# A change to a kernel

A Trainium2 kernel in raw Bass. Each change is traced through the code before it is run; then its result is given, and at the end why.

## The inputs

From the reference program:

~~~python
kernel_name = 'mk_perceiver_d1_seqx_r4_73dd31'
~~~

The reference program's inputs, by name, type and shape:

~~~text
x: float32 [1, 128, 512]
ctx_2048: float32 [1, 12544, 512]
mask_BxS2_ff1: float32 [1, 12544]
L0_xattn_Wq: float32 [512, 512]
L0_xattn_bq: float32 [512]
L0_xattn_Wk: float32 [512, 512]
L0_xattn_bk: float32 [512]
L0_xattn_Wv: float32 [512, 512]
L0_xattn_bv: float32 [512]
L0_xattn_Wqf: float32 [64, 32]
L0_xattn_Wkf: float32 [64, 32]
L0_xattn_Wo: float32 [512, 512]
L0_xattn_bo: float32 [512]
L0_attn_w_qkv: float32 [1536, 512]
L0_attn_w_swiglu: float32 [4096, 512]
L0_attn_w_out: float32 [512, 2048]
L0_ffn_w_router: float32 [2, 512]
L0_ffn_w_fc: float32 [2, 2048, 512]
L0_ffn_w_proj: float32 [2, 512, 2048]
~~~

## The kernel

This version passes the check below. Parts that the changes do not touch are left out, as marked.

~~~python
import concourse.bass as bass
from concourse import mybir
from contextlib import ExitStack
P = 128
D = 512
KC = D // P
NH = 16
HD = D // NH
FD = 64
NF = NH * FD
S_CTX = 12544
HALF = 256
CHUNK = 2 * HALF
TILES = CHUNK // P
NH_CTX = S_CTX // HALF
LAST = NH_CTX // 2
LAST_TILES = NH_CTX % 2 * (HALF // P)
NT = S_CTX // P
GRP = P // HD
GF = GRP * FD
NPAIR = NF // P
PAIR = 2 * HD
JOBS = 4
DFF = 2048
LN_EPS = 1e-5
RMS_EPS = 1.1920929e-07
DEN_EPS = 1e-8
CUM_EPS = 1e-6
SWI_HALF = KC * DFF
QKV_AT, SWI_AT = 0, KC * 3 * D
EARLY = SWI_AT + SWI_HALF
PIECE = 1024
NPIECE = EARLY // PIECE
STAGE = EARLY - 8 * PIECE
def perceiver_kernel(nc, x_in, ctx_in, mask_in, wq_in, bq_in, wk_in, bk_in, wv_in, bv_in, bdq_in, bdk_in,
                     bo_in, wo_in, early_in, swib_in, wout_in, wr_in, fc_in, proj_in, ident_in, tri_in, out):
    f32, f32r = mybir.dt.float32, mybir.dt.float32r
    ALU, ACT, AX = mybir.AluOpType, mybir.ActivationFunctionType, mybir.AxisListType
    ctx = ExitStack()
    with ctx:
        def sb(name, shape, dt=f32, where=ctx):
            return where.enter_context(nc.sbuf_tensor(name, shape, dt))
        def sem(name):
            return ctx.enter_context(nc.semaphore(name))
        early = sb("early", [P, EARLY])
        x_sb = sb("x_sb", [P, D])
        ident = sb("ident", [P, P])
# ... lines 48 to 50 left out
        ksum_acc = sb("ksum_acc", [P, NF])
# ... lines 52 to 61 left out
        wk_hi = sb("wk_hi", [P, KC, KC, P], f32r, phase)
        wk_lo = sb("wk_lo", [P, KC, KC, P], f32r, phase)
        ctx_raw = sb("ctx_raw", [P, KC, HALF], f32, phase)
        ctx_hi = sb("ctx_hi", [P, 2, KC, CHUNK], f32r, phase)
        ctx_lo = sb("ctx_lo", [P, 2, KC, CHUNK], f32r, phase)
        wv_hi = sb("wv_hi", [P, KC, D], f32r, phase)
# ... lines 68 to 101 left out
        fc1 = swi_b[:, :].rearrange("p (k n) -> p k n", k=KC)
        def staged(at, n):
            return early[:, STAGE + at:STAGE + at + n]
        wq = staged(0, KC * D).rearrange("p (k n) -> p k n", k=KC)
        wk_raw = staged(KC * D, KC * D).rearrange("p (m k n) -> p m k n", m=KC, k=KC)
        ctx_raw_b = early[:, 0:KC * HALF].rearrange("p (k t) -> p k t", k=KC)
        wv_raw = staged(2 * KC * D, KC * D).rearrange("p (k n) -> p k n", k=KC)
        z0 = staged(3 * KC * D, D)
        z0_T = staged(3 * KC * D + D, D).rearrange("p (k t) -> p k t", k=KC)
# ... lines 111 to 113 left out
        def bank(name):
            return ctx.enter_context(nc.psum_tensor(name, [P, 512], f32))
        k_bank = bank("k_bank")
        v_bank = bank("v_bank")
        f_ps = [bank("f_ps0"), bank("f_ps1")]
        kv_ps = ctx.enter_context(nc.psum_tensor("kv_ps", [P, NPAIR, 2, P], f32))
        kv_bank = [kv_ps[:, 2 * b:2 * b + 2, :, :].rearrange("p a b c -> p (a b c)") for b in range(4)]
        k_first = [k_bank, v_bank, kv_bank[2], kv_bank[3]]
        k_ps, v_ps = [k_bank[:, :], v_bank[:, :]], [kv_bank[1], kv_bank[2]]
        turn_ps = [kv_bank[3], f_ps[1]]
        o_ps = [v_bank[:, 0:D // 2], kv_bank[1][:, 0:D // 2]]
        half_ps = [kv_bank[0][:, 0:D // 2], kv_bank[3][:, 0:D // 2]]
        num_ps, den_ps = kv_bank[0], v_bank
        x_loaded = sem("x_loaded")
        ident_loaded = sem("ident_loaded")
        wk_loaded = [sem("wk_loaded0"), sem("wk_loaded1")]
        bdk_loaded = sem("bdk_loaded")
        bias_loaded = sem("bias_loaded")
        wq_loaded = sem("wq_loaded")
        wv_loaded = sem("wv_loaded")
        mask_loaded = sem("mask_loaded")
        ctx_loaded = sem("ctx_loaded")
        ctxb_loaded = sem("ctxb_loaded")
        early_loaded = sem("early_loaded")
        tail_small_loaded = sem("tail_small_loaded")
# ... lines 139 to 151 left out
        rms_ready = sem("rms_ready")
        wk_hi_ready = sem("wk_hi_ready")
        wk_lo_ready = sem("wk_lo_ready")
        bd_hi_ready = sem("bd_hi_ready")
        bd_lo_ready = sem("bd_lo_ready")
        wv_hi_ready = sem("wv_hi_ready")
        wv_lo_ready = sem("wv_lo_ready")
        z0_ready = sem("z0_ready")
        z0T_done = sem("z0T_done")
        z0T_ready = sem("z0T_ready")
        q_done = sem("q_done")
        q_ready = sem("q_ready")
        qf_done = sem("qf_done")
        qf_ready = sem("qf_ready")
        ctx_hi_ready = sem("ctx_hi_ready")
        ctx_lo_ready = sem("ctx_lo_ready")
        ctx0_lo_ready = sem("ctx0_lo_ready")
        k_done = sem("k_done")
        k_hi_ready = sem("k_hi_ready")
        k_lo_ready = sem("k_lo_ready")
        v_done = sem("v_done")
        v_hi_ready = sem("v_hi_ready")
        v_lo_ready = sem("v_lo_ready")
        f_done = sem("f_done")
        fb_ready = sem("fb_ready")
        fsum_ready = sem("fsum_ready")
# ... lines 178 to 206 left out
        hidT_done = sem("hidT_done")
        hidT_ready = sem("hidT_ready")
        down_done = sem("down_done")
        logit_done = sem("logit_done")
        logit_neg_ready = sem("logit_neg_ready")
        expl_ready = sem("expl_ready")
        fc_done = sem("fc_done")
        fc_half_ready = sem("fc_half_ready")
        out_ready = sem("out_ready")
        block = ctx.enter_context(nc.Block())
        @block.sync
        def _(sp):
            for b in range(2):
                ms = slice(2 * b, 2 * b + 2)
                sp.dma_start(wk_raw[:, ms, :, :], wk_in[:, ms, :, :]).then_inc(wk_loaded[b], 16)
                if b == 0:
                    sp.dma_start(ctx_raw[:, :, :], ctx_in[0, :, :, :]).then_inc(ctx_loaded, 16)
                    sp.dma_start(ctx_raw_b, ctx_in[1, :, :, :]).then_inc(ctxb_loaded, 16)
            sp.dma_start(wv_raw, wv_in).then_inc(wv_loaded, 16)
            sp.dma_start(x_sb[:, :], x_in).then_inc(x_loaded, 16)
            sp.dma_start(ident[:, :], ident_in).then_inc(ident_loaded, 16)
            sp.dma_start(wq, wq_in).then_inc(wq_loaded, 16)
            def load_half(h):
                sp.wait_ge(ctx_lo_ready, 2 * h - 2)
                sp.dma_start(ctx_raw[:, :, :], ctx_in[h, :, :, :]).then_inc(ctx_loaded, 16)
            sp.wait_ge(ctx0_lo_ready, 2)
            load_half(2)
            load_half(3)
            sp.wait_ge(wv_lo_ready, 2)
            sp.wait_ge(bd_lo_ready, 1)
            sp.wait_ge(qf_done, 2)
            with sp.Fori(4, 4 + NPIECE) as h:
                load_half(h)
                sp.dma_start(early[:, bass.ds((h - 4) * PIECE, PIECE)], early_in[h - 4, :, :])\
                  .then_inc(early_loaded, 16)
            with sp.Fori(4 + NPIECE, NH_CTX) as h:
                load_half(h)
            sp.wait_ge(k_done, KC * (LAST + 1))
            sp.dma_start(bv[:, :], bv_in).then_inc(tail_small_loaded, 16)
            sp.dma_start(bo[:, :], bo_in).then_inc(tail_small_loaded, 16)
            sp.dma_start(tri[:, :], tri_in).then_inc(tail_small_loaded, 16)
            sp.dma_start(w_router[:, :, :], wr_in).then_inc(tail_small_loaded, 16)
            sp.wait_ge(kv_done, NT + 1)
            sp.wait_ge(ksumT_done, 1)
            sp.dma_start(w_o[:, :, :], wo_in).then_inc(wo_loaded, 16)
            sp.dma_start(swi_b[:, :], swib_in).then_inc(swib_loaded, 16)
            sp.dma_start(w_out[:, :, :], wout_in).then_inc(wout_loaded, 16)
            sp.dma_start(fc0[:, :, :], fc_in[0, :, :, :]).then_inc(fc0_loaded, 16)
            sp.wait_ge(u_done, 2)
            sp.dma_start(proj0, proj_in[0, :, :, :]).then_inc(proj0_loaded, 16)
            sp.wait_ge(u_done, 4)
            sp.dma_start(fc1, fc_in[1, :, :, :]).then_inc(fc1_loaded, 16)
            sp.wait_ge(down_done, 2)
            sp.dma_start(w_out[:, :, :], proj_in[1, :, :, :]).then_inc(proj1_loaded, 16)
            for b in range(2):
                cols = slice(b * D // 2, (b + 1) * D // 2)
                sp.wait_ge(out_ready, b + 1)
                sp.dma_start(out[0, :, cols], hid[:, 0, cols]).then_inc(out_stored, 16)
            sp.wait_ge(out_stored, 32)
        @block.gpsimd
        def _(pool):
            pool.memset(half[:, :], -0.5).then_inc(consts_set, 1)
            pool.memset(ones[:, :], 1.0).then_inc(consts_set, 1)
            pool.memset(ksum_acc[:, :], 0.0).then_inc(consts_set, 1)
            def rstd(n, col, m):
                pool.wait_ge(var_ready, n)
                pool.tensor_tensor(stat[:, col:col + m], stat[:, col:col + m],
                                   half[:, 0:1].to_broadcast([P, m]), ALU.pow).then_inc(rstd_ready, 1)
            def split_ctx_low(g, s, t):
                pool.wait_ge(ctx_hi_ready, g - 1)
                cols = slice(t * P, (t + 1) * P)
                pool.tensor_tensor(ctx_lo[:, s, :, cols], ctx_raw[:, :, t % 2 * P:(t % 2 + 1) * P],
                                   ctx_hi[:, s, :, cols].bitcast(f32), ALU.subtract).then_inc(ctx_lo_ready, 1)
            def add_features(n, t, first=False):
                pool.wait_ge(kf_ready, n + 1)
                pool.wait_ge(consts_set, 3) if first else pool.wait_ge(ksum_added, n)
                pool.tensor_tensor(ksum_acc[:, :].rearrange("p (j f) -> p j f", f=P),
                                   ksum_acc[:, :].rearrange("p (j f) -> p j f", f=P), kf[:, t % 2, :, :], ALU.add)\
                    .then_inc(ksum_added, 1)
            def period(c, s, splits=TILES):
                n = TILES * c
                for t in range(TILES):
                    if t < splits:
                        split_ctx_low(n + 2 * TILES + t, s, t)
                    add_features(n + t, t)
            for b in range(2):
                pool.wait_ge(ctx_hi_ready, b + 1)
                cols = slice(b * HALF, (b + 1) * HALF)
                pool.tensor_tensor(ctx_lo[:, 0, KC - 1, cols], (ctx_raw, ctx_raw_b)[b][:, KC - 1, :],
                                   ctx_hi[:, 0, KC - 1, cols].bitcast(f32), ALU.subtract).then_inc(ctx_lo_ready, 1)
            pool.wait_ge(consts_set, 3)
            rstd(1, 8, 1)
            pool.wait_ge(wv_hi_ready, 1)
            pool.tensor_tensor(wv_lo[:, KC // 2:KC, :], wv_raw[:, KC // 2:KC, :],
                               wv_hi[:, KC // 2:KC, :].bitcast(f32), ALU.subtract).then_inc(wv_lo_ready, 1)
            for t in range(TILES):
                split_ctx_low(TILES + t, 1, t)
            for t in range(TILES):
                split_ctx_low(2 * TILES + t, 0, t)
                add_features(t, t, first=t == 0)
            with pool.Fori(1, LAST - 3, 2) as c:
                period(c, 1)
                period(c + 1, 0)
            period(LAST - 3, 1)
            period(LAST - 2, 0, splits=LAST_TILES)
            period(LAST - 1, 1, splits=0)
            pool.wait_ge(k_done, KC * (LAST + 1))
            pool.memset(kv_k[:, :, :], 0.0).then_inc(kv_zero, 1)
            pool.memset(ksum_k[:, :, :], 0.0).then_inc(kv_zero, 1)
            pool.wait_ge(tail_small_loaded, 16 * 4)
            pool.wait_ge(den_left, 1)
            pool.tensor_tensor(att[:, :].rearrange("p (h e) -> p h e", h=NH),
                               bv[:, :].rearrange("p (h e) -> p h e", h=NH),
                               den[:, :].unsqueeze(2).to_broadcast([P, NH, HD]), ALU.mult).then_inc(bv_den_ready, 1)
            rstd(2, 8, 2)
            for i in range(2):
                pool.wait_ge(squares_ready, i + 1)
                pool.tensor_tensor(stat[:, 10 + i:11 + i], stat[:, 10 + i:11 + i], rms_eps[:, :], ALU.add)\
                    .then_inc(square_eps, 1)
                pool.wait_ge(square_eps, i + 1)
                pool.tensor_tensor(stat[:, 10 + i:11 + i], stat[:, 10 + i:11 + i], half[:, 0:1], ALU.pow)\
                    .then_inc(rms_ready, 1)
            rstd(3, 8, 1)
        @block.scalar
        def _(act):
            act.wait_ge(consts_set, 1)
            act.activation(stat[:, 31:32], half[:, :], ACT.Copy)
            act.dma_start(bias_cols[:, 0:KC], bq_in).then_inc(bias_loaded, 16)
            act.dma_start(bias_cols[:, KC:2 * KC], bk_in).then_inc(bias_loaded, 16)
            act.dma_start(bdk, bdk_in).then_inc(bdk_loaded, 16)
            act.dma_start(bdq, bdq_in).then_inc(wq_loaded, 16)
            act.dma_start(mask[:, :], mask_in).then_inc(mask_loaded, 16)
            def split_ctx_high(h, s, t):
                act.wait_ge(ctx_loaded, 16 * h)
                act.activation(ctx_hi[:, s, :, t * P:(t + 1) * P], ctx_raw[:, :, t % 2 * P:(t % 2 + 1) * P], ACT.Copy)\
                   .then_inc(ctx_hi_ready, 1)
            def keys_high(c, s, m, src, n):
                act.wait_ge(k_done, KC * c + m + 1)
                for h in range(2):
                    rows = slice(PAIR * h, PAIR * (h + 1))
                    act.activation(keys_2[rows, s, 2 * m + h, 0:n], src[rows, 0:n], ACT.Identity,
                                   bias=bias_cols[rows, KC + m:KC + m + 1]).then_inc(k_hi_ready, 1)
            def values_high(n, t, first, bank=v_bank):
                act.wait_ge(v_done, n + 1)
                if not first:
                    act.wait_ge(kv_done, n - 1)
                act.activation(v_2[:, t % 2, :, 0, :], bank[:, :].rearrange("p (j e) -> p j e", e=PAIR),
                               ACT.Copy).then_inc(v_hi_ready, 1)
            def features_share(n, i, first):
                job = JOBS * n + i
                act.wait_ge(f_done, job + 1)
                if not (first and i < 2):
                    act.wait_ge(fsum_ready, job - 1)
                act.activation(fb[:, i % 2, :, :], f_ps[i % 2][:, :].rearrange("p (j x f) -> p j x f", j=2, x=2)
                               [:, :, 1, :], ACT.Copy).then_inc(fb_ready, 1)
            def features_high(n, t):
                act.wait_ge(kf_ready, n + 1)
                act.activation(kf_2[:, t % 2, :, 0, :], kf[:, t % 2, :, :], ACT.Copy).then_inc(kf_hi_ready, 1)
            def features_high_last(b):
                act.wait_ge(kf_ready, NT + b)
                js = slice(b * NPAIR // 2, (b + 1) * NPAIR // 2)
                act.activation(kf_2[:, 1, js, 0, :], kf[:, 1, js, :], ACT.Copy).then_inc(kf_hi_ready, 1)
            def tile(n, t, first=False, keys=(), splits=()):
                features_share(n, 0, first and t == 0)
                if not (first and t == 0):
                    features_high(n - 1, t - 1)
                features_share(n, 1, first and t == 0)
                values_high(n, t, first)
                for x in splits:
                    split_ctx_high(*x)
                features_share(n, 2, False)
                features_share(n, 3, False)
                for k in keys:
                    keys_high(*k)
            def tile_last(n, t):
                features_share(n, 0, False)
                features_high(n - 1, t - 1)
                for i in (1, 2):
                    features_share(n, i, False)
                values_high(n, t, False, k_bank if t else v_bank)
                features_share(n, 3, False)
            def period(c, s, splits=TILES, keys=CHUNK):
                n = TILES * c
                for t in range(TILES):
                    tile(n + t, t, keys=((c + 1, 1 - s, t, k_bank, keys),),
                         splits=((2 * c + 4 + t // 2, s, t),) if t < splits else ())
            def split_wk_high(b):
                ms = slice(2 * b, 2 * b + 2)
                act.wait_ge(wk_loaded[b], 16)
                act.activation(wk_hi[:, ms, :, :], wk_raw[:, ms, :, :], ACT.Copy).then_inc(wk_hi_ready, 1)
            split_wk_high(0)
            act.wait_ge(ctx_loaded, 16)
            act.activation(ctx_hi[:, 0, :, 0:HALF], ctx_raw[:, :, :], ACT.Copy).then_inc(ctx_hi_ready, 1)
            act.wait_ge(ctxb_loaded, 16)
            act.activation(ctx_hi[:, 0, :, HALF:CHUNK], ctx_raw_b, ACT.Copy).then_inc(ctx_hi_ready, 1)
            split_wk_high(1)
            act.wait_ge(bdk_loaded, 16)
            act.activation(bd[:, 0, :], bdk, ACT.Copy).then_inc(bd_hi_ready, 1)
            act.wait_ge(wv_loaded, 16)
            act.activation(wv_hi[:, :, :], wv_raw, ACT.Copy).then_inc(wv_hi_ready, 1)
            act.wait_ge(bias_loaded, 32)
            for m in range(KC):
                keys_high(0, 0, m, k_first[m], CHUNK)
                split_ctx_high(2 + m // 2, 1, m)
            for t in range(TILES):
                tile(t, t, first=t < 2, keys=((1, 1, t, k_bank, CHUNK),), splits=((4 + t // 2, 0, t),))
            with act.Fori(1, LAST - 3, 2) as c:
                period(c, 1)
                period(c + 1, 0)
            period(LAST - 3, 1)
            period(LAST - 2, 0, splits=LAST_TILES)
            period(LAST - 1, 1, splits=0, keys=HALF)
            for t in range(LAST_TILES):
                tile_last(NT - LAST_TILES + t, t)
# ... lines 421 to 424 left out
            for h in range(2):
                rows, cols = slice(FD * h, FD * (h + 1)), slice(HD * h, HD * (h + 1))
                last = act.activation(ksum_k[rows, :, cols],
                                      v_bank[rows, :].rearrange("p (j e) -> p j e", e=PAIR)[:, :, cols], ACT.Copy)
# ... lines 429 to 455 left out
            for n in range(2 * DFF // D):
                act.wait_ge(fc_done, n + 1)
                if n >= 2:
                    act.wait_ge(hid_ready, DFF // D + n - 1)
                act.activation(gate[:, n % 2, :], k_ps[n % 2], ACT.Copy, scale=0.5)\
                   .then_inc(fc_half_ready, 1)
        @block.tensor
        def _(pe):
            def three(out_ps, st_hi, st_lo, mv_hi, mv_lo, start, stop, **kw):
                pe.matmul(out_ps, st_lo, mv_hi, start=start, stop=False, **kw)
                pe.matmul(out_ps, st_hi, mv_lo, start=False, stop=False, **kw)
                return pe.matmul(out_ps, st_hi, mv_hi, start=False, stop=stop, **kw)
            def keys_0(m, b):
                cols = slice(b * HALF, (b + 1) * HALF)
                for k in range(KC):
                    last = three(k_first[m][:, cols], wk_hi[:, m, k, :], wk_lo[:, m, k, :], ctx_hi[:, 0, k, cols],
                                 ctx_lo[:, 0, k, cols], k == 0, k == KC - 1)
                if b == 1:
                    last.then_inc(k_done, 1)
            def keys(c, s, m, jobs, n=CHUNK):
                pe.wait_ge(ctx_lo_ready, TILES * c + n // P - 2)
                pe.wait_ge(k_lo_ready, 2 * (KC * c + m))
                for k in range(KC):
                    last = three(k_bank[:, 0:n], wk_hi[:, m, k, :], wk_lo[:, m, k, :],
                                 ctx_hi[:, s, k, 0:n], ctx_lo[:, s, k, 0:n], k == 0, k == KC - 1)
                    if k == KC - 1:
                        last.then_inc(k_done, 1)
                    if k % 2 == 0:
                        feature_job(*jobs[k // 2])
            def value_step(n, s, t, k, bank=v_bank):
                last = three(bank[:, :], ctx_hi[:, s, k, t * P:(t + 1) * P], ctx_lo[:, s, k, t * P:(t + 1) * P],
                             wv_hi[:, k, :], wv_lo[:, k, :], k == 0, k == KC - 1)
                if k == KC - 1:
                    last.then_inc(v_done, 1)
            def values(n, s, t, jobs):
                pe.wait_ge(v_lo_ready, n)
                for k in range(KC):
                    value_step(n, s, t, k)
                    if k % 2 == 0:
                        feature_job(*jobs[k // 2])
            def values_last(n, s, t, jobs):
                pe.wait_ge(v_lo_ready, n - t)
                if t == 1:
                    pe.wait_ge(k_lo_ready, 2 * KC * (LAST + 1))
                for k in range(KC):
                    value_step(n, s, t, k, k_bank if t else v_bank)
                    feature_job(*jobs[k])
                    if t == 1 and k in (1, 2):
                        if k == 1:
                            pe.wait_ge(v_lo_ready, NT - 1)
                            pe.wait_ge(ksum_added, NT - LAST_TILES)
                        feature_sums(0, k - 1)
            def values_0(jobs):
# ... lines 509 to 521 left out
                value_step(0, 0, 0, 3)
            def feature_job(c, s, n, t, i, first=False):
                if t == 0:
                    pe.wait_ge(k_lo_ready, 2 * (KC * c + i + 1))
                if not (first and t == 0 and i < 2):
                    pe.wait_ge(fsum_ready, JOBS * n + i - 1)
                for j in (2 * i, 2 * i + 1):
                    last = pe.matmul(f_ps[i % 2][:, (j % 2) * 2 * P:(j % 2 + 1) * 2 * P],
                                     keys_2[:, s, j, t * P:(t + 1) * P], bd[:, :, :].rearrange("p x f -> p (x f)"),
                                     start=True, stop=True)
                last.then_inc(f_done, 1)
            def key_values(n, t, first=False):
                pe.wait_ge(v_lo_ready, n + 1)
                pe.wait_ge(kf_lo_ready, n + 1)
                for j in range(NPAIR):
                    last = key_value(j, t, first and j % 2 == 0, False)
                last.then_inc(kv_done, 1)
            def key_value(j, t, start, stop):
                return pe.matmul(kv_ps[:, j, :, :].rearrange("p x f -> p (x f)"),
                                 v_2[:, t % 2, j, :, :].rearrange("p x e -> p (x e)"),
                                 kf_2[:, t % 2, j, :, :].rearrange("p x f -> p (x f)"),
                                 start=start, stop=stop, skip_group_check=True)
            def feature_sums(part, b):
                for j in range(b * NPAIR // 2, (b + 1) * NPAIR // 2):
                    last = pe.matmul(v_bank[:, j * PAIR:(j + 1) * PAIR],
                                     kf[:, part - 1, j, :] if part else ksum_acc[:, j * P:(j + 1) * P], ones[:, :],
                                     start=part == 0 and j == 0, stop=part == LAST_TILES, skip_group_check=True)
                return last
            def period_0():
                for t in range(TILES):
# ... lines 552 to 560 left out
                    if t > 0:
                        key_values(t - 1, t + 1, first=t == 1)
            def period(c, s, n_keys=CHUNK):
                n = TILES * c
                for t in range(TILES):
                    jobs = [(c, s, n + t, t, i) for i in range(JOBS)]
                    values(n + t, s, t, jobs[0:2])
                    keys(c + 1, 1 - s, t, jobs[2:4], n_keys)
                    key_values(n + t - 1, t + 1)
            def period_last(c, s):
# ... lines 571 to 581 left out
                for b in range(2):
# ... lines 583 to 585 left out
                    last.then_inc(kv_done, 1)
            def keep_warm(n, by=None, of=None):
                for _ in range(n):
                    pe.matmul(k_bank[:, :], ident[:, :] if by is None else by, x_sb[:, :] if of is None else of,
                              start=True, stop=True)
            def transposes(ps, src):
                for k in range(KC):
                    last = pe.transpose(ps[:, k * P:(k + 1) * P], src[:, k * P:(k + 1) * P], ident[:, :])
                return last
            def rows(ps, act_t, w, at, start=True, stop=True, turned=0, n=D):
                for k in range(KC):
                    if turned and k % 2 == 0:
                        pe.wait_ge(actT_ready, 2 * turned - 1 + k // 2)
                    last = pe.matmul(ps, act_t[:, k, :], w[:, k, at:at + n], start=start and k == 0,
                                     stop=stop and k == KC - 1)
                return last
            pe.wait_ge(consts_set, 3)
            keep_warm(6, ksum_acc[:, 0:P], ksum_acc[:, 0:D])
            pe.wait_ge(wk_lo_ready, 1)
            for b in range(2):
                pe.wait_ge(ctx0_lo_ready, b + 1)
                pe.wait_ge(ctx_lo_ready, b + 1)
                keys_0(0, b)
                keys_0(1, b)
            pe.wait_ge(wk_lo_ready, 2)
            for m in (2, 3):
                for b in range(2):
                    keys_0(m, b)
                if m == 2:
                    pe.wait_ge(ident_loaded, 16)
                    pe.wait_ge(z0_ready, 2)
                    transposes(f_ps[0], z0).then_inc(z0T_done, 1)
            pe.wait_ge(z0T_ready, 1)
            pe.wait_ge(wq_loaded, 32)
            for m in range(KC):
                for k in range(KC):
                    last = pe.matmul(f_ps[1][:, m * P:(m + 1) * P], wq[:, k, m * P:(m + 1) * P],
                                     z0_T[:, k, :], start=k == 0, stop=k == KC - 1)
            last.then_inc(q_done, 1)
            pe.wait_ge(bd_lo_ready, 1)
# ... lines 626 to 651 left out
            last.then_inc(num_done, 1)
            def turn(n, src, ps):
                for b in range(2):
                    pe.wait_ge(act_ready, 2 * n - 1 + b)
                    for k in (0, 1):
                        last = pe.transpose(ps[b][:, k * P:(k + 1) * P], src[:, (2 * b + k) * P:(2 * b + k + 1) * P],
                                            ident[:, :])
                    last.then_inc(actT_done, 1)
# ... lines 660 to 669 left out
            for k in range(KC):
                last = pe.matmul(k_ps[0], act_T[:, k, :], w_qkv[:, k, 0:D], start=k == 0, stop=k == KC - 1)
                if k == 2:
                    pe.wait_ge(expk_ready, 1)
                    pe.matmul(f_ps[0][:, :], tri[:, :], wexp, start=True, stop=True).then_inc(cum_done, 1)
            last.then_inc(qkv_done, 1)
            rows(v_ps[0], act_T, w_qkv, 2 * D).then_inc(qkv_done, 1)
            pe.wait_ge(wval_ready, 1)
            pe.matmul(f_ps[1][:, :], tri[:, :], wval, start=True, stop=True).then_inc(cum_done, 1)
            turn(3, att, turn_ps)
            def hidden_turn(n):
                pe.wait_ge(hid_ready, n + 1)
                if n >= 2:
                    pe.wait_ge(hidT_ready, n - 1)
                transposes(f_ps[n % 2], hid[:, n % 2, :]).then_inc(hidT_done, 1)
            def hidden_down(n, w, at, first, last_one):
                pe.wait_ge(hidT_ready, n + 1)
                for b, k in ([(b, k) for b in range(2) for k in range(KC)] if last_one else
                             [(b, k) for k in range(KC) for b in range(2)]):
                    last = pe.matmul(half_ps[b], hid_T2[n % 2][:, k, :], w[:, at + k, b * D // 2:(b + 1) * D // 2],
                                     start=first and k == 0, stop=last_one and k == KC - 1)
                    if last_one and k == KC - 1:
                        last.then_inc(down_done, 1)
# ... lines 693 to 730 left out
                    hidden_down(nd + m, proj0 if m < nd else w_out, (m % nd) * KC, m == 0, n == 2 * nd + 1)
        @block.vector
        def _(dve):
            links = [0]
            def link(ins):
                links[0] += 1
                ins.then_inc(chain, 1)
                dve.wait_ge(chain, links[0])
            halves = [slice(0, D // 2), slice(D // 2, D)]
            def layer_norm(n, dst, src, ready):
                link(dve.bn_stats(stat[:, 0:6], src))
                link(dve.bn_aggr(stat[:, 6:8], stat[:, 0:6]))
                dve.tensor_scalar(stat[:, 8:9], stat[:, 7:8], LN_EPS, None, ALU.add).then_inc(var_ready, 1)
                dve.wait_ge(rstd_ready, n)
                for cols in halves:
                    dve.tensor_scalar(dst[:, cols], src[:, cols], stat[:, 6:7], stat[:, 8:9],
                                      ALU.subtract, ALU.mult).then_inc(ready, 1)
            def keys_low(c, s, m, src, n):
                for h in range(2):
                    dve.wait_ge(k_hi_ready, 2 * (KC * c + m) + h + 1)
                    rows, other = slice(PAIR * h, PAIR * (h + 1)), slice(PAIR * (1 - h), PAIR * (2 - h))
                    dve.scalar_tensor_tensor(
                        out=keys_2[other, s, 2 * m + h, 0:n], in0=src[rows, 0:n],
                        scalar=bias_cols[rows, KC + m:KC + m + 1],
                        in1=keys_2[rows, s, 2 * m + h, 0:n].bitcast(f32), op0=ALU.add, op1=ALU.subtract)\
                       .then_inc(k_lo_ready, 1)
            def values_low(n, t, bank=v_bank):
                dve.wait_ge(v_hi_ready, n + 1)
                dve.tensor_tensor(v_2[:, t % 2, :, 1, :], bank[:, :].rearrange("p (j e) -> p j e", e=PAIR),
                                  v_2[:, t % 2, :, 0, :].bitcast(f32), ALU.subtract).then_inc(v_lo_ready, 1)
            def features_sum(n, t, i, first):
                if i == 0 and not first:
                    dve.wait_ge(ksum_added, n - 1)
                    dve.wait_ge(kf_lo_ready, n - 1)
                dve.wait_ge(fb_ready, JOBS * n + i + 1)
                dve.tensor_tensor(kf[:, t % 2, 2 * i:2 * i + 2, :],
                                  f_ps[i % 2][:, :].rearrange("p (j x f) -> p j x f", j=2, x=2)[:, :, 0, :],
                                  fb[:, i % 2, :, :], ALU.add).then_inc(fsum_ready, 1)
            def masked_features(n, t):
                dve.wait_ge(fsum_ready, JOBS * n + JOBS)
                dve.tensor_scalar(kf[:, t % 2, :, :], kf[:, t % 2, :, :], 0.0, mask[:, bass.ds(n, 1)], ALU.max,
                                  ALU.mult)\
                   .then_inc(kf_ready, 1)
            def features_low(n, t):
                dve.wait_ge(kf_hi_ready, n + 1)
                dve.tensor_tensor(kf_2[:, t % 2, :, 1, :], kf[:, t % 2, :, :], kf_2[:, t % 2, :, 0, :].bitcast(f32),
                                  ALU.subtract)\
                   .then_inc(kf_lo_ready, 1)
            def features_low_last(b):
                js = slice(b * NPAIR // 2, (b + 1) * NPAIR // 2)
                dve.wait_ge(kf_hi_ready, NT + b)
                dve.tensor_tensor(kf_2[:, 1, js, 1, :], kf[:, 1, js, :], kf_2[:, 1, js, 0, :].bitcast(f32),
                                  ALU.subtract).then_inc(kf_lo_ready, 1)
            def masked_features_last(b):
                js = slice(b * NPAIR // 2, (b + 1) * NPAIR // 2)
                dve.tensor_scalar(kf[:, 1, js, :], kf[:, 1, js, :], 0.0, mask[:, NT - 1:NT], ALU.max, ALU.mult)\
                   .then_inc(kf_ready, 1)
            def tile(n, t, first=False, keys=()):
                features_sum(n, t, 0, first)
                if not (first and t == 0):
                    features_low(n - 1, t - 1)
                features_sum(n, t, 1, False)
                if first and t == 0:
                    queries_out()
                values_low(n, t)
                for i in range(2, JOBS):
                    features_sum(n, t, i, False)
                masked_features(n, t)
                for k in keys:
                    keys_low(*k)
            def tile_last(n, t):
                features_sum(n, t, 0, False)
                features_low(n - 1, t - 1)
                for i in (1, 2):
                    features_sum(n, t, i, False)
                values_low(n, t, k_bank if t else v_bank)
                features_sum(n, t, 3, False)
                if t < LAST_TILES - 1:
                    masked_features(n, t)
            def period(c, s, keys=CHUNK):
                n = TILES * c
                for t in range(TILES):
                    tile(n + t, t, keys=((c + 1, 1 - s, t, k_bank, keys),))
            def queries_out():
                for b in range(2):
                    dve.wait_ge(qf_done, b + 1)
                    dve.tensor_scalar(qf_T[:, 4 * b:4 * b + 4, :], kv_bank[b].rearrange("p (k t) -> p k t", k=4),
                                      0.0, None, ALU.max).then_inc(qf_ready, 1)
            def wk_low(b):
                ms = slice(2 * b, 2 * b + 2)
                dve.wait_ge(wk_hi_ready, b + 1)
                dve.tensor_tensor(wk_lo[:, ms, :, :], wk_raw[:, ms, :, :], wk_hi[:, ms, :, :].bitcast(f32),
                                  ALU.subtract).then_inc(wk_lo_ready, 1)
            def ctx0_low(b):
                cols = slice(b * HALF, (b + 1) * HALF)
                dve.wait_ge(ctx_hi_ready, b + 1)
                dve.tensor_tensor(ctx_lo[:, 0, 0:KC - 1, cols], (ctx_raw, ctx_raw_b)[b][:, 0:KC - 1, :],
                                  ctx_hi[:, 0, 0:KC - 1, cols].bitcast(f32), ALU.subtract).then_inc(ctx0_lo_ready, 1)
            wk_low(0)
            ctx0_low(0)
            ctx0_low(1)
            wk_low(1)
            dve.wait_ge(bd_hi_ready, 1)
            dve.tensor_tensor(bd[:, 1, :], bdk, bd[:, 0, :].bitcast(f32), ALU.subtract)\
               .then_inc(bd_lo_ready, 1)
            dve.wait_ge(x_loaded, 16)
            layer_norm(1, z0, x_sb[:, :], z0_ready)
            dve.wait_ge(wv_hi_ready, 1)
            dve.tensor_tensor(wv_lo[:, 0:KC // 2, :], wv_raw[:, 0:KC // 2, :],
                              wv_hi[:, 0:KC // 2, :].bitcast(f32), ALU.subtract).then_inc(wv_lo_ready, 1)
            dve.wait_ge(bias_loaded, 32)
            keys_low(0, 0, 0, k_first[0], CHUNK)
            keys_low(0, 0, 1, k_first[1], CHUNK)
            dve.wait_ge(z0T_done, 1)
            dve.tensor_copy(z0_T, f_ps[0][:, :].rearrange("p (k t) -> p k t", k=KC)).then_inc(z0T_ready, 1)
            keys_low(0, 0, 2, k_first[2], CHUNK)
            dve.wait_ge(q_done, 1)
            for m in range(KC):
                last = dve.tensor_scalar(q_T[:, m, :], f_ps[1][:, m * P:(m + 1) * P], bias_cols[:, m:m + 1],
                                         None, ALU.add)
            last.then_inc(q_ready, 1)
            keys_low(0, 0, 3, k_first[3], CHUNK)
            dve.wait_ge(mask_loaded, 16)
            for t in range(TILES):
                tile(t, t, first=t < 2, keys=((1, 1, t, k_bank, CHUNK),))
            with dve.Fori(1, LAST - 3, 2) as c:
                period(c, 1)
                period(c + 1, 0)
            period(LAST - 3, 1)
            period(LAST - 2, 0)
            period(LAST - 1, 1, keys=HALF)
            for t in range(LAST_TILES):
                tile_last(NT - LAST_TILES + t, t)
# ... lines 864 to 883 left out
            def by_head(a):
                return a.rearrange("p (h e) -> p h e", h=NH)
            def per_head(a):
                return a.unsqueeze(2).to_broadcast([P, NH, HD])
# ... lines 888 to 894 left out
            def turned(n):
                for b in range(2):
                    dve.wait_ge(actT_done, 2 * n - 1 + b)
                    dve.tensor_copy(act_T[:, 2 * b:2 * b + 2, :],
                                    turn_ps[b][:, 0:2 * P].rearrange("p (k t) -> p k t", k=2))\
                       .then_inc(actT_ready, 1)
            turned(1)
            link(dve.tensor_tensor(x1[:, :], x_sb[:, :], bo[:, :], ALU.add))
            def centered(done, n, ps):
                for b, cols in enumerate(halves):
                    dve.wait_ge(done, n + b)
                    link(dve.tensor_tensor(x1[:, cols], x1[:, cols], ps[b], ALU.add))
                    link(dve.bn_stats(moments[:, b, :], x1[:, cols]))
                link(dve.bn_aggr(stat[:, 6:8], moments[:, :, :].rearrange("p b s -> p (b s)")))
                for cols in halves:
                    dve.tensor_scalar(att[:, cols], x1[:, cols], stat[:, 6:7], None, ALU.subtract).then_inc(act_ready, 1)
            centered(o_done, 1, o_ps)
            dve.tensor_scalar(stat[:, 8:9], stat[:, 7:8], LN_EPS, None, ALU.add)
# ... lines 913 to 927 left out
            for cols in halves:
                dve.tensor_tensor(att[:, cols], f_ps[1][:, cols], rcum[:, cols], ALU.mult).then_inc(act_ready, 1)
            turned(3)
            def hidden_turned(n):
                dve.wait_ge(hidT_done, n + 1)
                dve.tensor_copy(hid_T2[n % 2][:, :, :], f_ps[n % 2][:, :].rearrange("p (k t) -> p k t", k=KC))\
                   .then_inc(hidT_ready, 1)
# ... lines 935 to 966 left out
            for b, cols in enumerate(halves):
                dve.wait_ge(down_done, 3 + b)
                dve.tensor_tensor(hid[:, 0, cols], x1[:, cols], half_ps[b], ALU.add).then_inc(out_ready, 1)
def kernel(**inputs):
    import numpy as np
# ... lines 972 to 974 left out
    def by_in(w):
        n_out, n_in = w.shape
        return w.T.reshape(n_in // P, P, n_out).transpose(1, 0, 2)
    def blocks(w, heads):
        b = np.zeros((HD * heads, FD * heads), w.dtype)
        for h in range(heads):
            b[HD * h:HD * (h + 1), FD * h:FD * (h + 1)] = w.T
        return b
# ... lines 983 to 986 left out
    arrays = {
# ... lines 988 to 997 left out
        "bdk": np.tile(blocks(a["L0_xattn_Wkf"], 2), (2, 1)),
# ... lines 999 to 1011 left out
    args = [nc.dram_tensor(k, v.shape, mybir.dt.from_np(v.dtype), kind="ExternalInput").ap()
            for k, v in arrays.items()]
    args.append(nc.dram_tensor("out_0", (1, P, D), mybir.dt.float32, kind="ExternalOutput").ap())
# ... lines 1015 to 1018 left out
~~~

## The check

Each version is built for the chip and then run in the instruction-level simulator with its race detector on. The run must end, and the outputs must be finite and agree with the reference within bounds. A version can fail by a data race, a semaphore race, a deadlock, NaN or inf, wrong values, a read of memory that it has not written, or a refusal by the build. The simulator fills memory that was never written with NaN and refuses most reads of bytes that still belong to an earlier tile.

## Change 1, to the kernel above

~~~diff
--- before.py
+++ after.py
@@ -126,7 +126,8 @@
         num_ps, den_ps = kv_bank[0], v_bank
         x_loaded = sem("x_loaded")
         ident_loaded = sem("ident_loaded")
-        wk_loaded = [sem("wk_loaded0"), sem("wk_loaded1")]
+        wk_loaded = [sem(f"wk_loaded{i}") for i in range(3)]
+        ctxa_loaded = [sem("ctxa_loaded0"), sem("ctxa_loaded1")]
         bdk_loaded = sem("bdk_loaded")
         bias_loaded = sem("bias_loaded")
         wq_loaded = sem("wq_loaded")
@@ -165,6 +166,8 @@
         qf_ready = sem("qf_ready")
         ctx_hi_ready = sem("ctx_hi_ready")
         ctx_lo_ready = sem("ctx_lo_ready")
+        ctx3_loaded = sem("ctx3_loaded")
+        ctx0_hi_ready = sem("ctx0_hi_ready")
         ctx0_lo_ready = sem("ctx0_lo_ready")
         k_done = sem("k_done")
         k_hi_ready = sem("k_hi_ready")
@@ -213,25 +216,32 @@
         fc_done = sem("fc_done")
         fc_half_ready = sem("fc_half_ready")
         out_ready = sem("out_ready")
+        wk_parts = [slice(0, 1), slice(1, 2), slice(2, 4)]
+        ctx0_parts = [(ctx_raw, slice(0, 2), 0), (ctx_raw, slice(2, 4), 0), (ctx_raw_b, slice(0, 2), HALF),
+                      (ctx_raw_b, slice(2, 4), HALF)]
         block = ctx.enter_context(nc.Block())
         @block.sync
         def _(sp):
+            def load_wk(i):
+                sp.dma_start(wk_raw[:, wk_parts[i], :, :], wk_in[:, wk_parts[i], :, :]).then_inc(wk_loaded[i], 16)
+            load_wk(0)
             for b in range(2):
-                ms = slice(2 * b, 2 * b + 2)
-                sp.dma_start(wk_raw[:, ms, :, :], wk_in[:, ms, :, :]).then_inc(wk_loaded[b], 16)
-                if b == 0:
-                    sp.dma_start(ctx_raw[:, :, :], ctx_in[0, :, :, :]).then_inc(ctx_loaded, 16)
-                    sp.dma_start(ctx_raw_b, ctx_in[1, :, :, :]).then_inc(ctxb_loaded, 16)
+                ks = ctx0_parts[b][1]
+                sp.dma_start(ctx_raw[:, ks, :], ctx_in[0, :, ks, :]).then_inc(ctxa_loaded[b], 16)
+            load_wk(1)
+            load_wk(2)
+            sp.dma_start(x_sb[:, :], x_in).then_inc(x_loaded, 16)
+            sp.dma_start(ctx_raw_b, ctx_in[1, :, :, :]).then_inc(ctxb_loaded, 16)
+            sp.dma_start(ident[:, :], ident_in).then_inc(ident_loaded, 16)
             sp.dma_start(wv_raw, wv_in).then_inc(wv_loaded, 16)
-            sp.dma_start(x_sb[:, :], x_in).then_inc(x_loaded, 16)
-            sp.dma_start(ident[:, :], ident_in).then_inc(ident_loaded, 16)
             sp.dma_start(wq, wq_in).then_inc(wq_loaded, 16)
             def load_half(h):
-                sp.wait_ge(ctx_lo_ready, 2 * h - 2)
+                sp.wait_ge(ctx_lo_ready, 2 * h - 4)
                 sp.dma_start(ctx_raw[:, :, :], ctx_in[h, :, :, :]).then_inc(ctx_loaded, 16)
             sp.wait_ge(ctx0_lo_ready, 2)
-            load_half(2)
-            load_half(3)
+            sp.dma_start(ctx_raw[:, :, :], ctx_in[2, :, :, :]).then_inc(ctx_loaded, 16)
+            sp.wait_ge(ctx0_lo_ready, 4)
+            sp.dma_start(ctx_raw_b, ctx_in[3, :, :, :]).then_inc(ctx3_loaded, 16)
             sp.wait_ge(wv_lo_ready, 2)
             sp.wait_ge(bd_lo_ready, 1)
             sp.wait_ge(qf_done, 2)
@@ -272,10 +282,10 @@
                 pool.wait_ge(var_ready, n)
                 pool.tensor_tensor(stat[:, col:col + m], stat[:, col:col + m],
                                    half[:, 0:1].to_broadcast([P, m]), ALU.pow).then_inc(rstd_ready, 1)
-            def split_ctx_low(g, s, t):
-                pool.wait_ge(ctx_hi_ready, g - 1)
+            def split_ctx_low(g, s, t, raw=ctx_raw):
+                pool.wait_ge(ctx_hi_ready, g - TILES + 1)
                 cols = slice(t * P, (t + 1) * P)
-                pool.tensor_tensor(ctx_lo[:, s, :, cols], ctx_raw[:, :, t % 2 * P:(t % 2 + 1) * P],
+                pool.tensor_tensor(ctx_lo[:, s, :, cols], raw[:, :, t % 2 * P:(t % 2 + 1) * P],
                                    ctx_hi[:, s, :, cols].bitcast(f32), ALU.subtract).then_inc(ctx_lo_ready, 1)
             def add_features(n, t, first=False):
                 pool.wait_ge(kf_ready, n + 1)
@@ -289,18 +299,13 @@
                     if t < splits:
                         split_ctx_low(n + 2 * TILES + t, s, t)
                     add_features(n + t, t)
-            for b in range(2):
-                pool.wait_ge(ctx_hi_ready, b + 1)
-                cols = slice(b * HALF, (b + 1) * HALF)
-                pool.tensor_tensor(ctx_lo[:, 0, KC - 1, cols], (ctx_raw, ctx_raw_b)[b][:, KC - 1, :],
-                                   ctx_hi[:, 0, KC - 1, cols].bitcast(f32), ALU.subtract).then_inc(ctx_lo_ready, 1)
             pool.wait_ge(consts_set, 3)
             rstd(1, 8, 1)
             pool.wait_ge(wv_hi_ready, 1)
             pool.tensor_tensor(wv_lo[:, KC // 2:KC, :], wv_raw[:, KC // 2:KC, :],
                                wv_hi[:, KC // 2:KC, :].bitcast(f32), ALU.subtract).then_inc(wv_lo_ready, 1)
             for t in range(TILES):
-                split_ctx_low(TILES + t, 1, t)
+                split_ctx_low(TILES + t, 1, t, (ctx_raw, ctx_raw_b)[t // 2])
             for t in range(TILES):
                 split_ctx_low(2 * TILES + t, 0, t)
                 add_features(t, t, first=t == 0)
@@ -337,8 +342,10 @@
             act.dma_start(bdq, bdq_in).then_inc(wq_loaded, 16)
             act.dma_start(mask[:, :], mask_in).then_inc(mask_loaded, 16)
             def split_ctx_high(h, s, t):
-                act.wait_ge(ctx_loaded, 16 * h)
-                act.activation(ctx_hi[:, s, :, t * P:(t + 1) * P], ctx_raw[:, :, t % 2 * P:(t % 2 + 1) * P], ACT.Copy)\
+                act.wait_ge(ctx_loaded, 16 * (h - 2))
+                split_tile_high(s, t)
+            def split_tile_high(s, t, raw=ctx_raw):
+                act.activation(ctx_hi[:, s, :, t * P:(t + 1) * P], raw[:, :, t % 2 * P:(t % 2 + 1) * P], ACT.Copy)\
                    .then_inc(ctx_hi_ready, 1)
             def keys_high(c, s, m, src, n):
                 act.wait_ge(k_done, KC * c + m + 1)
@@ -390,24 +397,36 @@
                 for t in range(TILES):
                     tile(n + t, t, keys=((c + 1, 1 - s, t, k_bank, keys),),
                          splits=((2 * c + 4 + t // 2, s, t),) if t < splits else ())
-            def split_wk_high(b):
-                ms = slice(2 * b, 2 * b + 2)
-                act.wait_ge(wk_loaded[b], 16)
-                act.activation(wk_hi[:, ms, :, :], wk_raw[:, ms, :, :], ACT.Copy).then_inc(wk_hi_ready, 1)
+            def split_wk_high(i):
+                act.wait_ge(wk_loaded[i], 16)
+                act.activation(wk_hi[:, wk_parts[i], :, :], wk_raw[:, wk_parts[i], :, :], ACT.Copy).then_inc(wk_hi_ready, 1)
+            def split_ctx0_high(i):
+                raw, ks, at = ctx0_parts[i]
+                act.activation(ctx_hi[:, 0, ks, at:at + HALF], raw[:, ks, :], ACT.Copy).then_inc(ctx0_hi_ready, 1)
             split_wk_high(0)
-            act.wait_ge(ctx_loaded, 16)
-            act.activation(ctx_hi[:, 0, :, 0:HALF], ctx_raw[:, :, :], ACT.Copy).then_inc(ctx_hi_ready, 1)
+            for i in range(2):
+                act.wait_ge(ctxa_loaded[i], 16)
+                split_ctx0_high(i)
+            split_wk_high(1)
+            split_wk_high(2)
             act.wait_ge(ctxb_loaded, 16)
-            act.activation(ctx_hi[:, 0, :, HALF:CHUNK], ctx_raw_b, ACT.Copy).then_inc(ctx_hi_ready, 1)
-            split_wk_high(1)
+            split_ctx0_high(2)
+            split_ctx0_high(3)
             act.wait_ge(bdk_loaded, 16)
             act.activation(bd[:, 0, :], bdk, ACT.Copy).then_inc(bd_hi_ready, 1)
-            act.wait_ge(wv_loaded, 16)
-            act.activation(wv_hi[:, :, :], wv_raw, ACT.Copy).then_inc(wv_hi_ready, 1)
             act.wait_ge(bias_loaded, 32)
             for m in range(KC):
                 keys_high(0, 0, m, k_first[m], CHUNK)
-                split_ctx_high(2 + m // 2, 1, m)
+                if m == 0:
+                    act.wait_ge(wv_loaded, 16)
+                    act.activation(wv_hi[:, :, :], wv_raw, ACT.Copy).then_inc(wv_hi_ready, 1)
+                if m == 1:
+                    act.wait_ge(ctx_loaded, 16)
+                    for t in (0, 1):
+                        split_tile_high(1, t)
+            act.wait_ge(ctx3_loaded, 16)
+            for t in (2, 3):
+                split_tile_high(1, t, ctx_raw_b)
             for t in range(TILES):
                 tile(t, t, first=t < 2, keys=((1, 1, t, k_bank, CHUNK),), splits=((4 + t // 2, 0, t),))
             with act.Fori(1, LAST - 3, 2) as c:
@@ -465,15 +484,17 @@
                 pe.matmul(out_ps, st_lo, mv_hi, start=start, stop=False, **kw)
                 pe.matmul(out_ps, st_hi, mv_lo, start=False, stop=False, **kw)
                 return pe.matmul(out_ps, st_hi, mv_hi, start=False, stop=stop, **kw)
-            def keys_0(m, b):
+            def keys_0(m, b, first=False):
                 cols = slice(b * HALF, (b + 1) * HALF)
                 for k in range(KC):
+                    if first and k % 2 == 0:
+                        pe.wait_ge(ctx0_lo_ready, 2 * b + k // 2 + 1)
                     last = three(k_first[m][:, cols], wk_hi[:, m, k, :], wk_lo[:, m, k, :], ctx_hi[:, 0, k, cols],
                                  ctx_lo[:, 0, k, cols], k == 0, k == KC - 1)
                 if b == 1:
                     last.then_inc(k_done, 1)
             def keys(c, s, m, jobs, n=CHUNK):
-                pe.wait_ge(ctx_lo_ready, TILES * c + n // P - 2)
+                pe.wait_ge(ctx_lo_ready, TILES * (c - 1) + n // P)
                 pe.wait_ge(k_lo_ready, 2 * (KC * c + m))
                 for k in range(KC):
                     last = three(k_bank[:, 0:n], wk_hi[:, m, k, :], wk_lo[:, m, k, :],
@@ -600,18 +621,14 @@
                                      stop=stop and k == KC - 1)
                 return last
             pe.wait_ge(consts_set, 3)
-            keep_warm(6, ksum_acc[:, 0:P], ksum_acc[:, 0:D])
-            pe.wait_ge(wk_lo_ready, 1)
-            for b in range(2):
-                pe.wait_ge(ctx0_lo_ready, b + 1)
-                pe.wait_ge(ctx_lo_ready, b + 1)
-                keys_0(0, b)
-                keys_0(1, b)
-            pe.wait_ge(wk_lo_ready, 2)
-            for m in (2, 3):
-                for b in range(2):
-                    keys_0(m, b)
-                if m == 2:
+            keep_warm(3, ksum_acc[:, 0:P], ksum_acc[:, 0:D])
+            for m in range(KC):
+                if m < 3:
+                    pe.wait_ge(wk_lo_ready, m + 1)
+                keys_0(m, 0, m == 0)
+            for m in range(KC):
+                keys_0(m, 1, m == 0)
+                if m == 0:
                     pe.wait_ge(ident_loaded, 16)
                     pe.wait_ge(z0_ready, 2)
                     transposes(f_ps[0], z0).then_inc(z0T_done, 1)
@@ -737,10 +754,11 @@
                 ins.then_inc(chain, 1)
                 dve.wait_ge(chain, links[0])
             halves = [slice(0, D // 2), slice(D // 2, D)]
-            def layer_norm(n, dst, src, ready):
+            def moments_of(src):
                 link(dve.bn_stats(stat[:, 0:6], src))
                 link(dve.bn_aggr(stat[:, 6:8], stat[:, 0:6]))
                 dve.tensor_scalar(stat[:, 8:9], stat[:, 7:8], LN_EPS, None, ALU.add).then_inc(var_ready, 1)
+            def normed(n, dst, src, ready):
                 dve.wait_ge(rstd_ready, n)
                 for cols in halves:
                     dve.tensor_scalar(dst[:, cols], src[:, cols], stat[:, 6:7], stat[:, 8:9],
@@ -816,34 +834,37 @@
                     dve.wait_ge(qf_done, b + 1)
                     dve.tensor_scalar(qf_T[:, 4 * b:4 * b + 4, :], kv_bank[b].rearrange("p (k t) -> p k t", k=4),
                                       0.0, None, ALU.max).then_inc(qf_ready, 1)
-            def wk_low(b):
-                ms = slice(2 * b, 2 * b + 2)
-                dve.wait_ge(wk_hi_ready, b + 1)
-                dve.tensor_tensor(wk_lo[:, ms, :, :], wk_raw[:, ms, :, :], wk_hi[:, ms, :, :].bitcast(f32),
-                                  ALU.subtract).then_inc(wk_lo_ready, 1)
-            def ctx0_low(b):
-                cols = slice(b * HALF, (b + 1) * HALF)
-                dve.wait_ge(ctx_hi_ready, b + 1)
-                dve.tensor_tensor(ctx_lo[:, 0, 0:KC - 1, cols], (ctx_raw, ctx_raw_b)[b][:, 0:KC - 1, :],
-                                  ctx_hi[:, 0, 0:KC - 1, cols].bitcast(f32), ALU.subtract).then_inc(ctx0_lo_ready, 1)
+            def wk_low(i):
+                dve.wait_ge(wk_hi_ready, i + 1)
+                dve.tensor_tensor(wk_lo[:, wk_parts[i], :, :], wk_raw[:, wk_parts[i], :, :],
+                                  wk_hi[:, wk_parts[i], :, :].bitcast(f32), ALU.subtract).then_inc(wk_lo_ready, 1)
+            def ctx0_low(i):
+                raw, ks, at = ctx0_parts[i]
+                dve.wait_ge(ctx0_hi_ready, i + 1)
+                dve.tensor_tensor(ctx_lo[:, 0, ks, at:at + HALF], raw[:, ks, :],
+                                  ctx_hi[:, 0, ks, at:at + HALF].bitcast(f32), ALU.subtract).then_inc(ctx0_lo_ready, 1)
             wk_low(0)
             ctx0_low(0)
             ctx0_low(1)
             wk_low(1)
+            wk_low(2)
+            dve.wait_ge(x_loaded, 16)
+            moments_of(x_sb[:, :])
+            ctx0_low(2)
+            ctx0_low(3)
+            normed(1, z0, x_sb[:, :], z0_ready)
             dve.wait_ge(bd_hi_ready, 1)
             dve.tensor_tensor(bd[:, 1, :], bdk, bd[:, 0, :].bitcast(f32), ALU.subtract)\
                .then_inc(bd_lo_ready, 1)
-            dve.wait_ge(x_loaded, 16)
-            layer_norm(1, z0, x_sb[:, :], z0_ready)
+            dve.wait_ge(bias_loaded, 32)
+            keys_low(0, 0, 0, k_first[0], CHUNK)
+            dve.wait_ge(z0T_done, 1)
+            dve.tensor_copy(z0_T, f_ps[0][:, :].rearrange("p (k t) -> p k t", k=KC)).then_inc(z0T_ready, 1)
             dve.wait_ge(wv_hi_ready, 1)
             dve.tensor_tensor(wv_lo[:, 0:KC // 2, :], wv_raw[:, 0:KC // 2, :],
                               wv_hi[:, 0:KC // 2, :].bitcast(f32), ALU.subtract).then_inc(wv_lo_ready, 1)
-            dve.wait_ge(bias_loaded, 32)
-            keys_low(0, 0, 0, k_first[0], CHUNK)
-            keys_low(0, 0, 1, k_first[1], CHUNK)
-            dve.wait_ge(z0T_done, 1)
-            dve.tensor_copy(z0_T, f_ps[0][:, :].rearrange("p (k t) -> p k t", k=KC)).then_inc(z0T_ready, 1)
-            keys_low(0, 0, 2, k_first[2], CHUNK)
+            for m in (1, 2):
+                keys_low(0, 0, m, k_first[m], CHUNK)
             dve.wait_ge(q_done, 1)
             for m in range(KC):
                 last = dve.tensor_scalar(q_T[:, m, :], f_ps[1][:, m * P:(m + 1) * P], bias_cols[:, m:m + 1],
~~~

### Trace

1. The diff, hunk by hunk.
 - Semaphores: `wk_loaded` grows from 2 to 3; `ctxa_loaded[0..1]`, `ctx3_loaded` and `ctx0_hi_ready` are new.
 - `wk_parts` has 3 slices of `m`; `ctx0_parts` has 4 (buffer, k-pair, column) triples.
 - SP: half 0 is loaded in two k-pairs, half 2 into `ctx_raw`, half 3 into `ctx_raw_b`; `load_half` waits for `2 * h - 4`.
 - Pool: `split_ctx_low` waits for `g - TILES + 1` and takes `raw`; the chunk-0 low part for `KC - 1` is removed.
 - ACT: `split_ctx_high` waits for `16 * (h - 2)`; the startup is reordered, and `wv_hi` moves after the first `keys_high`.
 - PE: `keys_0` gains inner waits; `keys` waits for `TILES * (c - 1) + n // P`; all b=0 halves come before the b=1 halves; the transposes follow `keys_0(0, 1)`.
 - DVE: `layer_norm` is split in two; chunk-0 lows cover all k in four parts; `bd`, `wv_lo` and the `z0_T` copy move.

2. Constants. NH_CTX = 12544/256 = 49, LAST = 24, LAST_TILES = 2, NT = 98. EARLY = 6144 + 8192 = 14336, NPIECE = 14, STAGE = 6144. `ctx_raw_b` is `early[:, 0:1024]`, which is exactly piece 0 and lies below the staged area.

3. Does `ctx_hi_ready` still match? Chunk 0 now increments `ctx0_hi_ready`, so global tile g ≥ 4 is increment g-3. The pool waits for g-3: tile 4 gives 1, tile 8 gives 5, tile 97 gives 94. ACT issues tiles 4,5 at `m == 1`, then 6,7 after the loop, then 8 onward inside `tile`. The order is the same and ACT is the only incrementer, so this matches.

4. Does `ctx_lo_ready` match? Only the pool increments it now, and tile g is again increment g-3. `keys(1, ...)` waits for 0+4 = 4, all of chunk 1. A middle trip, c = 10, waits for 40, which is tile 43, the last of chunk 10. The last, c = 24 with n = 256, waits for 92+2 = 94, tile 97. The pool makes 94 increments in all, so the last wait can be met and is not early.

5. Loads. `ctx_loaded` counts half 2 as 16, half 4 as 32, half 48 as 16·46. `split_ctx_high(4, ...)` waits for 32 and h = 48 for 736; both are exact. `load_half(4)` waits for `ctx_lo_ready` 4, `load_half(5)` for 6 (tiles 8,9 of half 4), `load_half(48)` for 92 (tile 95, end of half 47). Could two loads on `ctx_loaded` be in flight together? Each reload follows the pool's use of the previous half, which follows ACT's wait for that full count. The Trainium skill's DMA page warns that two in-flight DMAs sharing a semaphore let a wait pass early; here they do not overlap, and the two early `ctx_raw` pieces have separate semaphores.

6. Is `ctx_raw` overwritten too soon by half 2? SP waits for `ctx0_lo_ready` 2. DVE's parts 0 and 1 are both of `ctx_raw`, and each waits for `ctx0_hi_ready` i+1, so ACT's reads are covered too. Half 3 over `ctx_raw_b` waits for 4, parts 2 and 3. Closed.

7. Piece 0 of `early_in` overwrites `ctx_raw_b`, which now holds half 3. Could it land before tiles 6 and 7 are split? At h = 4 it is issued after `load_half(4)`, whose wait for 4 covers pool tiles 4 to 7; the pool's reads followed `ctx_hi_ready`, hence ACT's reads and `ctx3_loaded`. The wait closes it, exactly at the limit.

8. The staged area (pieces 6 to 13). `wk_raw` is read by `wk_low(0..2)`, which complete before the PE can pass `wk_lo_ready` 3 and so before `qf_done` 2. `wv_raw` has readers ACT, DVE and pool, joined by `wv_lo_ready` 2. `bdk` is held by `bd_lo_ready`. `z0` and `z0_T` are read by the PE before `q_done`. The SP waits are unchanged and still cover these.

9. First PE work. `keys_0(0, 0, True)` waits for `wk_lo_ready` 1, then `ctx0_lo_ready` 1 before k=0 and 2 before k=2; `keys_0(0, 1, True)` waits for 3 and 4. Parts 0..3 are (half 0, k 0-1), (half 0, k 2-3), (half 1, k 0-1), (half 1, k 2-3), agreeing with `2 * b + k // 2 + 1`. `wk_parts` are m=0, m=1, m=2-3, agreeing with waits 1, 2, 3. The removed pool writes of `KC - 1` are replaced, since `ks` reaches `slice(2, 4)`. No byte of `ctx_lo` slot 0 is unwritten.

10. PSUM groups. Each of the four `k_first` banks gets columns 0:256 finished, then columns 256:512 opened by `start`. The Trainium skill's PSUM page says the flag clears bits over the whole bank but not data. The first half needs no more accumulation, so its values stand. Readers wait for `k_done`, issued only at b=1, and the PE has by then left that bank; the matmuls complete in order.

11. Deadlock at startup? ACT: wk 0, ctx 0/1, wk 1/2, ctx 2/3, `bd`, then `keys_high(0)` on `k_done` 1. DVE: `wk_low(0)`, `ctx0_low(0)`, `ctx0_low(1)`, `wk_low(1)`, `wk_low(2)`, `moments_of`, `ctx0_low(2)`, `ctx0_low(3)`, `normed` on `rstd_ready` 1. The pool's `rstd(1, 8, 1)` depends only on constants and `var_ready`. PE reaches `k_done` 1, then waits for `z0_ready` 2, already upstream. DVE `keys_low(0)` needs ACT alone; `z0T_done` needs the PE alone; `wv_hi_ready` needs ACT after `keys_high(0)`. `keys_low(1)` and `(2)` need `k_done` 2 and 3, and PE issues those after the transposes without waiting for DVE again. PE then needs `z0T_ready`, made earlier. No cycle.

12. ACT later: at `m == 1` it waits for half 2, whose load needs `ctx0_lo_ready` 2; `ctx3_loaded` needs 4. Both are upstream. The pool waits for `wv_hi_ready` before its splits, and ACT's `wv_hi` needs nothing of the pool but its opening memsets. `ctx_hi` slot 0 is rewritten in `tile` only after `values_high` waits for `v_done`, and chunk-0 keys ended before `keys_high(0, 0, 3, ...)`.

13. The layer norm. `bn_stats` and `bn_aggr` keep `link`; `stat[:, 8:9]` goes to the pool by `var_ready` and returns by `rstd_ready`. The lows placed between touch no `stat` column. `f_ps[0]` is copied before PE passes `z0T_ready`. Legality: the new operands are slices of already used SBUF tensors, and five semaphores are added.

14. Left-out lines, among others: parts of `kernel`, `period_0`, `period_last`, `values_0` and the ACT, PE and DVE tails. A use there of the old counts or of `layer_norm` cannot be seen; no printed line shows one.

15. Weighing: every renumbered wait agrees at first, middle and last trip, and no printed access is left unordered. The riskiest new access is half 3 in `ctx_raw_b` against early piece 0, closed by `sp.wait_ge(ctx_lo_ready, 2 * h - 4)` at h = 4. The forecast is a pass.

Verdict before the run: it passes the check (chance of passing: 88 in 100).

### Result

The version passed the check. It also gave the right result on a Trainium2 chip.

## Why change 1 passed

A near version failed with a semaphore race:

~~~text
SemaphoreRace: Activation (I-361) waits for semaphore $112 ctx_loaded >= 16, which can be met by SP (I-63) (incremented it to 16) and also by SP (I-65) (incremented it to 32): on hardware the wait may pass after either.
~~~

From that version to this one:

~~~diff
--- before.py
+++ after.py
@@ -167,4 +167,5 @@
         ctx_hi_ready = sem("ctx_hi_ready")
         ctx_lo_ready = sem("ctx_lo_ready")
+        ctx3_loaded = sem("ctx3_loaded")
         ctx0_hi_ready = sem("ctx0_hi_ready")
         ctx0_lo_ready = sem("ctx0_lo_ready")
@@ -241,5 +242,5 @@
             sp.dma_start(ctx_raw[:, :, :], ctx_in[2, :, :, :]).then_inc(ctx_loaded, 16)
             sp.wait_ge(ctx0_lo_ready, 4)
-            sp.dma_start(ctx_raw_b, ctx_in[3, :, :, :]).then_inc(ctx_loaded, 16)
+            sp.dma_start(ctx_raw_b, ctx_in[3, :, :, :]).then_inc(ctx3_loaded, 16)
             sp.wait_ge(wv_lo_ready, 2)
             sp.wait_ge(bd_lo_ready, 1)
@@ -341,6 +342,8 @@
             act.dma_start(bdq, bdq_in).then_inc(wq_loaded, 16)
             act.dma_start(mask[:, :], mask_in).then_inc(mask_loaded, 16)
-            def split_ctx_high(h, s, t, raw=ctx_raw):
-                act.wait_ge(ctx_loaded, 16 * (h - 1))
+            def split_ctx_high(h, s, t):
+                act.wait_ge(ctx_loaded, 16 * (h - 2))
+                split_tile_high(s, t)
+            def split_tile_high(s, t, raw=ctx_raw):
                 act.activation(ctx_hi[:, s, :, t * P:(t + 1) * P], raw[:, :, t % 2 * P:(t % 2 + 1) * P], ACT.Copy)\
                    .then_inc(ctx_hi_ready, 1)
@@ -419,8 +422,10 @@
                     act.activation(wv_hi[:, :, :], wv_raw, ACT.Copy).then_inc(wv_hi_ready, 1)
                 if m == 1:
-                    split_ctx_high(2, 1, 0)
-                    split_ctx_high(2, 1, 1)
+                    act.wait_ge(ctx_loaded, 16)
+                    for t in (0, 1):
+                        split_tile_high(1, t)
+            act.wait_ge(ctx3_loaded, 16)
             for t in (2, 3):
-                split_ctx_high(3, 1, t, ctx_raw_b)
+                split_tile_high(1, t, ctx_raw_b)
             for t in range(TILES):
                 tile(t, t, first=t < 2, keys=((1, 1, t, k_bank, CHUNK),), splits=((4 + t // 2, 0, t),))
~~~

The easiest place to break is the early loading of half 3. The change moves it into `ctx_raw_b`, and SP issues it after `sp.wait_ge(ctx0_lo_ready, 4)`. That wait says chunk 0's buffers are free; it says nothing about half 2 having landed, so both loads can be in flight.

In the near version both loads incremented `ctx_loaded`. ACT's `split_ctx_high(2, 1, 0)` waited for 16 * (2 - 1) = 16, which the message says SP (I-63) or SP (I-65) can meet; these are likely the loads of half 2 and half 3. The rule comes from the message, and the Trainium skill's DMA page agrees: a wait on a semaphore shared by two in-flight DMAs can pass before the first has fully landed.

Here half 3 has `ctx3_loaded`, and `ctx_loaded` counts only loads into `ctx_raw`. Half 4 is issued after `sp.wait_ge(ctx_lo_ready, 2 * h - 4)`, value 4, so tiles 4 to 7 are split and half 2 has been consumed. The counts shift to match: `16 * (h - 2)` gives 32 for half 4 and 736 for half 48. In the kernel before the change, `load_half(3)` waited for `ctx_lo_ready` 4, which implied half 2 had been read. The near version on a chip: not run.

The trace in hindsight. The forecast was right. Step 5 decided it: it counted `ctx_loaded` as 16 for half 2, 32 for half 4 and 736 for half 48, and asked whether two loads on it could overlap, citing the shared-semaphore warning. It named the early pieces' separate semaphores but did not spell out that half 3 needs `ctx3_loaded` for the same reason; step 7 used that semaphore only as part of the chain. Step 8 leaned on where `qf_done` is raised and where `bdk` lies, both left out, and step 14 on other left-out lines. The pass settles those doubts for the simulator, and the chip run gave the right result.

To carry over. When a load is moved earlier into a second buffer, check whether it can now be in flight with another load on the same semaphore; if so, and some wait counts one of them without the other, either the second load's issue has to wait until the first has landed or been consumed, as before the change, or each gets its own semaphore, and later counts on the old one are shifted to match.
